# A change to a kernel

A Trainium2 kernel in raw Bass. Each change is traced through the code before it is run; then its result is given, and at the end why.

## The inputs

From the reference program:

~~~python
kernel_name = 'mk_prb_d1_jaxref_r8_4b669b'
~~~

The reference program's inputs, by name, type and shape:

~~~text
L0_attn_x: float32 [16, 512, 128]
L0_attn_W_qkv: float32 [128, 3072]
L0_attn_b_qkv: float32 [3072]
L0_attn_W_out: float32 [1024, 128]
L0_attn_b_out: float32 [128]
L0_ffn_wqkv: float32 [2, 128, 1536]
L0_ffn_q_scale: float32 [2, 64]
L0_ffn_k_scale: float32 [2, 64]
L0_ffn_wo: float32 [2, 512, 128]
L0_ffn_ln_g: float32 [2, 128]
L0_ffn_ln_b: float32 [2, 128]
L0_ffn_w1: float32 [2, 128, 682]
L0_ffn_b1: float32 [2, 682]
L0_ffn_w2: float32 [2, 341, 128]
L0_ffn_b2: float32 [2, 128]
~~~

## The kernel

This version passes the check below. Parts that the changes do not touch are left out, as marked.

~~~python
import itertools
import numpy as np
from contextlib import ExitStack
import concourse.bass as bass
from concourse import mybir
F32 = mybir.dt.float32
F32R = mybir.dt.float32r
BF16 = mybir.dt.bfloat16
ALU = mybir.AluOpType
ACT = mybir.ActivationFunctionType
AX = mybir.AxisListType
BATCH, SEQ, DIM = 16, 512, 128
P = 128
TILES = SEQ // P
HEAD = 64
HEADS = 16
PAIRS = HEADS * HEAD // P
WINDOW = 64
DEPTH = 2
LHEADS = 8
LPAIRS = LHEADS * HEAD // P
INNER = LHEADS * HEAD
HID = int(DIM * 4 * 2 / 3)
HID_CHUNKS = [(c, min(P, HID - c)) for c in range(0, HID, P)]
BAND = P + WINDOW
BLOCK = WINDOW
BLOCKS = SEQ // BLOCK
QK_SCALE = 8.0
EPS = 1e-5
MASK_ROW = 16000.0
MASK_CAUSAL = -5.0
MASK_BAND = -float(2.0 ** 110)
CAUSAL_AT = [0, 512, 1024, 896]
CAUSAL_USES = [(0, 512, [(0, 0)]), (512, 512, [(1, 0), (3, 384)]), (1024, 256, [(2, 0)])]
MAX_USES = [[(0, 0), (1, P)], [(2, 0)], [(3, 0)]]
A_ROUND = [("a_proj", 1), ("a_st", 0), ("a_ot", -1), ("a_max", 1), ("a_out", -1), ("a_pv", 0, 0),
           ("a_neg", 1), ("a_pv", 0, 1)]
F_ROUND = [("f_st", 0), ("f_max", 1), ("f_ot", -1), ("f_pv", 0, 0), ("f_neg", 1), ("f_pv", 0, 1)]
F_FRONT = [("f_q", 0), ("f_k", 0), ("f_v", 0), ("f_q", 1), ("f_qt", 0), ("f_k", 1), ("f_kt", 0), ("f_v", 1),
           ("f_q", 2), ("f_qt", 1), ("f_k", 2), ("f_kt", 1), ("f_v", 2), ("f_q", 3), ("f_qt", 2), ("f_k", 3), ("f_kt", 2),
           ("f_v", 3), ("f_qt", 3), ("f_kt", 3)]
RING = 8
def both(us):
    return [("pe", u, (), (2 * k, 2 * k + 1), ()) for k, u in enumerate(us)]
STEPS = {
# ... lines 46 to 66 left out
    "f_pv": [("pe", 0.64, (), (0,), ()), ("dve", 0.65, (0,), (), (0,))],
    "f_ot": [("pe", 0.46, (), (0,), ()), ("act", 0.62, (0,), (), (0,))],
    "f_wo": [("pe", 3.45, (), (0,), ()), ("dve", 1.45, (0,), (), (0,))],
    "f_mean": [("pe", 0.87, (), (0,), ()), ("act", 1.25, (0,), (), (0,))],
    "f_var": [("pe", 0.9, (), (0,), ()), ("dve", 0.15, (0,), (), (0,)), ("pool", 0.95, (1,), (), ())],
    "f_rep": [("pe", 1.0, (), (0,), ()), ("dve", 0.8, (0,), (), (0,)), ("act", 0.75, (1,), (), ())],
    "f_gate": [("pe", 0.9, (), (k,), ()) for k in range(3)] + [("act", us, (k,), (), (k,)) for k, us in enumerate((2.0, 0.7, 0.6))],
    "f_up": [("pe", 0.9, (), (0,), ()), ("dve", 0.78, (0,), (), (0,))],
    "f_down": [("pe", 2.6, (), (0,), ()), ("dve", 1.55, (0,), (), (0,))],
    "out": [("pe", 1.82, (), (0,), ()), ("dve", 0.75, (0,), (), (0,))]}
TILING = {"a_max": "rows", "a_st": "rows", "f_max": "rows", "f_st": "rows", "a_pv": "columns", "f_pv": "columns"}
CHANGE = 0.09
HOP = {"pe": 0.15, "act": 0.1, "dve": 0.15, "pool": 0.2, "sp": 0.1}
def rounds(steps, pairs, layer=()):
    return [(step[0], *layer, r + step[1], *step[2:]) for r in range(-1, pairs + 1) for step in steps
            if 0 <= r + step[1] < pairs]
def attention_round(r):
    out = []
    for step in A_ROUND:
        task = (step[0], r + step[1], *step[2:])
        if 0 <= task[1] < PAIRS:
            out.append(task)
            if task[0] == "a_proj" and task[1] % 2 == 0:
                out.append(("a_v", task[1] // 2, 0))
            elif task[0] == "a_max" and task[1] % 2 == 0:
                out.append(("a_v", task[1] // 2, 1))
    return out
def layer_tasks(l):
    start = [("norm",), ("f_first",)] if l == 0 else []
    tail = [(kind, l) for kind in ("f_wo", "f_mean", "f_var", "f_rep", "f_gate")] + [("f_up", l, j) for j in range(len(HID_CHUNKS))]
    return start + [(kind, l, t) for kind, t in F_FRONT] + rounds(F_ROUND, LPAIRS, (l,)) + tail + [("f_down", l)] + \
        ([("out",)] if l == DEPTH - 1 else [])
ATTENTION = [("xt",)] + [task for r in range(-1, PAIRS + 1) for task in attention_round(r)]
A_FRONT = ("xt", "a_proj", "a_v", "a_max", "a_neg")
STREAMS = [layer_tasks(0), layer_tasks(1), [task for task in ATTENTION if task[0] in A_FRONT],
           [task for task in ATTENTION if task[0] not in A_FRONT]]
LAST_UP = len(HID_CHUNKS) - 1
def pair_before(i, kind, p, *rest):
    return [(i, (kind, p, *rest), 0) if p >= 0 else (i - 1, (kind, p + PAIRS, *rest), 0)]
def needs(i, task):
    kind, at = task[0], task[1:]
# ... lines 108 to 111 left out
    if kind in ("a_max", "a_st"):
        return [(i, ("a_neg", *at), 99), (i, ("a_proj", *at), 99)] if kind == "a_st" else [(i, ("a_proj", *at), 99)]
    if kind in ("f_neg", "a_neg"):
        return [(i, (kind[:2] + "max", *at), 99)] + (pair_before(i, "a_st", at[0] - 2) if kind == "a_neg" else [])
    if kind in ("a_ot", "f_ot"):
        return [(i, (kind[:2] + "pv", *at, 1), 99)]
    if kind in ("f_qt", "f_kt"):
# ... lines 119 to 124 left out
        if at[1]:
            return [(i, ("f_k", at[0], at[1] - 1), 0)]
        return first + [(i + 1, ("f_k", 0, TILES - 1), 0) if at[0] else (i - 2, ("f_k", 1, TILES - 1), 0)]
    if kind == "f_mean":
        return [(i, ("f_wo", *at), 99), (i + 1, ("f_down", 0), 0) if at[0] else (i - 2, ("f_down", 1), 0)]
    if kind == "f_down":
        return [(i, ("f_up", at[0], LAST_UP), 99)] + ([] if at[0] else [(i - 1, ("f_wo", 1), 0)])
    return {
# ... lines 133 to 137 left out
        "f_k": lambda: [(i, ("f_q", *at), 0)],
        "f_st": lambda: [(i, ("f_neg", *at), 99)],
        "f_wo": lambda: [(i, ("f_ot", at[0], LPAIRS - 1), 99)],
        "f_var": lambda: [(i, ("f_mean", *at), 99)],
        "f_rep": lambda: [(i, ("f_var", *at), 99)],
        "f_gate": lambda: [(i, ("f_rep", *at), 99)],
        "f_up": lambda: [(i, ("f_gate", at[0]), 3 + at[1])],
        "xt": lambda: [(i, ("f_first",), 0), (i - 1, ("a_proj", PAIRS - 1), 1), (i - 1, ("a_v", PAIRS // 2 - 1, 1), 0)],
        "out": lambda: [(i, ("f_down", DEPTH - 1), 99), (i, ("a_out", PAIRS - 1), 99)]}.get(kind, lambda: [])()
def holds(kind, k):
    return {("f_q", 1): [("f_k", 3)], ("f_k", 1): [("f_q", 3)], ("f_q", 2): [("f_k", 5)], ("f_k", 2): [("f_q", 4)],
            ("f_q", 4): [("f_k", 6)], ("f_k", 5): [("f_q", 6)], ("f_q", 6): [("f_qt", 0)], ("f_k", 6): [("f_kt", 0)],
            ("a_st", 3): [("a_pv", 0)], ("f_st", 1): [("f_pv", 0)], ("a_ot", 1): [("a_out", 0)]}.get((kind, k), [])
LAST_OF = {kind: len(steps) - 1 for kind, steps in STEPS.items()}
CLAIMS = {kind: 1 + max((b for *_, claims, _ in steps for b in claims), default=-1) for kind, steps in STEPS.items()}
ON_PE = {kind: sum(us for engine, us, *_ in steps if engine == "pe") for kind, steps in STEPS.items()}
class Course:
    def __init__(self, idle, tiling, engines, slots, used, done, latest, at, before):
        self.tiling = tiling
        self.idle, self.engines, self.slots, self.used = idle, engines, slots, used
        self.done, self.latest, self.at, self.before = done, latest, at, before
# ... lines 159 to 161 left out
        for j, other, k in needs(i, task):
# ... lines 163 to 167 left out
        for k, (engine, us, after, claims, freed) in enumerate(STEPS[task[0]]):
# ... lines 169 to 184 left out
    def after(self, i, task, at, idle, engines, ends, read):
        slots = list(self.slots)
        for slot, t in read:
            slots[slot] = t
        done = {**self.done, (i, task): ends}
        done.pop((i - 3, task), None)
        return Course(idle, TILING.get(task[0]) if ON_PE[task[0]] else self.tiling, engines, slots, self.used + CLAIMS[task[0]], done, {**self.latest, task[0]: ends}, at,
                      (self.before, (i, task)))
# ... lines 193 to 216 left out
        for _, _, course, i, task, at, got in found:
# ... lines 218 to 226 left out
ORDER = least_idle(40, (0.0, 1.4, 1.1, 1.2), 0.2, 0.05)
PLACE = {event: k for k, event in enumerate(ORDER)}
assert len(PLACE) == len(ORDER) == BATCH * sum(len(part) for part in STREAMS)
def earlier(i, task, which):
    for k in range(PLACE[i, task] - 1, -1, -1):
        if which(ORDER[k][1]):
            return ORDER[k]
    return None, None
def before_it(i, task, other):
    return earlier(i, task, lambda t: t == other)[0]
def numbered(marks):
    return [(event, m) for event in ORDER for m in marks.get(event[1][0], ())]
class Signal:
    def __init__(self, sem, marks):
        self.sem = sem
        self.at = {name: k + 1 for k, name in enumerate(numbered(marks))}
    def now(self, i, task, mark):
        return self.at[(i, task), mark]
    def wait(self, engine, i, task, mark):
        if i is not None:
            engine.wait_ge(self.sem, self.now(i, task, mark))
class Ring:
    def __init__(self, banks, filled, read, marks):
        self.banks, self.filled, self.read = banks, filled, read
        n = len(banks)
        self.use = {name: (k % n, k // n + 1) for k, name in enumerate(numbered(marks))}
    def slot(self, i, task, mark):
        return self.use[(i, task), mark][0]
    def bank(self, i, task, mark):
        return self.banks[self.slot(i, task, mark)]
    def wait_filled(self, engine, i, task, mark):
        if i is not None:
            slot, n = self.use[(i, task), mark]
            engine.wait_ge(self.filled[slot], n)
    def wait_read(self, engine, i, task, mark):
        if i is not None:
            slot, n = self.use[(i, task), mark]
            engine.wait_ge(self.read[slot], n)
    def latest(self, i, task, uses):
        last = {}
        for other, mark in uses:
            j = before_it(i, task, other)
            slot, n = self.use[(j, other), mark]
            last[slot] = max(last.get(slot, 0), n)
        return last
    def wait_all_read(self, engine, i, task, uses):
        for slot, n in self.latest(i, task, uses).items():
            engine.wait_ge(self.read[slot], n)
    def claim(self, engine, i, task, mark, after=()):
        return self.claims(engine, i, task, [mark], after)[0]
    def claims(self, engine, i, task, marks, after=()):
        last = self.latest(i, task, after)
        for mark in marks:
            slot, n = self.use[(i, task), mark]
            last[slot] = max(last.get(slot, 0), n - 1)
        for slot, n in last.items():
            if n > 0:
                engine.wait_ge(self.read[slot], n)
        return [self.bank(i, task, mark) for mark in marks]
    def raise_filled(self, ins, i, task, mark):
        ins.then_inc(self.filled[self.slot(i, task, mark)], 1)
    def raise_read(self, ins, i, task, mark):
        ins.then_inc(self.read[self.slot(i, task, mark)], 1)
# ... lines 290 to 297 left out
    scale = base[None, :] ** power[:, None]
    scale = np.concatenate([scale, scale], axis=-1)
# ... lines 300 to 304 left out
def prenorm_attention_and_local_transformer(nc, x, W_qkv, b_qkv, W_out, b_out, wqkv, q_scale, k_scale,
                                            wo, ln_g, ln_b, w1, b1, w2, b2, rope, out):
    ctx = ExitStack()
    with ctx:
        def sb(name, shape, dt=F32):
            return ctx.enter_context(nc.sbuf_tensor(name, shape, dt))
        def sem(name):
            return ctx.enter_context(nc.semaphore(name))
# ... lines 313 to 320 left out
        lng, lnb = sb("lng", [P, DEPTH]), sb("lnb", [P, DEPTH])
# ... lines 322 to 324 left out
        ident = sb("ident", [P, P])
# ... lines 326 to 335 left out
        minus_first = sb("minus_first", [P, P], BF16)
        masked_first = sb("masked_first", [P, P], BF16)
        minus_half = sb("minus_half", [P, LHEADS])
        center = sb("center", [P, P])
        mean_of = sb("mean_of", [P, 2])
        x_res = sb("x_res", [P, TILES, DIM])
        x_rows = sb("x_rows", [P, TILES, DIM])
        xT = [sb(f"xT_{s}", [P, SEQ], F32R) for s in ("hi", "lo")]
        lT = sb("lT", [P, SEQ])
        resid = [sb(f"resid{k}", [P, SEQ + 1]) for k in range(3)]
        yT = sb("yT", [P, SEQ])
        stats = sb("stats", [P, TILES, 6])
        mv = sb("mv", [P, TILES, 2])
        var_eps = sb("var_eps", [P, TILES])
        rstd = sb("rstd", [P, TILES])
        lvar = sb("lvar", [P, TILES])
        lrstd = sb("lrstd", [P, TILES])
        Qa = [sb(f"Qa{b}", [P, SEQ]) for b in range(2)]
        Ka = [sb(f"Ka{b}", [P, SEQ]) for b in range(2)]
# ... lines 355 to 361 left out
        aT = sb("aT", [P, SEQ])[:, :]
# ... lines 363 to 382 left out
        squares, turn_a, turn_b, turned = (scratch[:, k] for k in range(4))
        ff = sb("ff", [P, 3, SEQ])
        gate = [ff[:, j] for j in range(3)]
        squared, centred, scaled = (ff[:, j] for j in range(3))
        out_a = yT[:, :].rearrange("p (t d) -> p t d", t=TILES)
        OfT = Qf
        GLU = sb("GLU", [P, len(HID_CHUNKS), SEQ])
        below = GLU[:, 0, :].bitcast(BF16)[:, 0:SEQ]
        banks = [ctx.enter_context(nc.psum_tensor(f"bank{k}", [P, 512], F32)) for k in range(8)]
        psum = Ring(banks[0:RING], [sem(f"bank{k}_filled") for k in range(RING)],
                    [sem(f"bank{k}_read") for k in range(RING)], dict(
            a_proj="qk", a_v="v", a_neg="m", a_ot="o", a_out="u", f_first="h", f_q="q", f_k="k", f_v="v", f_qt="q", f_kt="k", f_neg="m", f_ot="o",
            f_wo="w", f_mean="c", f_var="v", f_rep="r", f_gate=(0, 1, 2), f_up="a", f_down="w", out="t", xt="x",
            a_max=[(u, j) for u in range(3) for j in range(2)], f_max=[(u, j) for u in range(2) for j in range(2)],
            a_st=[(u, j) for u in range(3) for j in range(2)], f_st=[(0, j) for j in range(2)],
            a_pv="v", f_pv="v"))
        xt_ready = Signal(sem("xt_ready"), dict(xt="x"))
        lt_ready = Signal(sem("lt_ready"), dict(f_rep="h"))
        squares_ready = Signal(sem("squares_ready"), dict(f_q="q", f_k="k"))
        rec_ready = Signal(sem("rec_ready"), dict(a_pv="r", f_pv="r"))
        sums_ready = Signal(sem("sums_ready"), dict(f_q="q", f_k="k"))
        norm_ready = Signal(sem("norm_ready"), dict(norm="saen"))
        rstd_ready = Signal(sem("rstd_ready"), dict(f_var="p", norm="p"))
        clip_ready = Signal(sem("clip_ready"), dict(f_q="q", f_k="k"))
        rnorm_ready = Signal(sem("rnorm_ready"), dict(f_q="q", f_k="k"))
        turned_ready = {"q": Signal(sem("turned_q_ready"), dict(f_q="q")), "k": Signal(sem("turned_k_ready"), dict(f_k="k"))}
        qk_ready = Signal(sem("qk_ready"), dict(f_q="q", f_k="k"))
        x_loaded, x_again, stored = (sem(name) for name in ("x_loaded", "x_again", "stored"))
        params, consts, tables, halved = (sem(name) for name in ("params", "consts", "tables", "halved"))
# ... lines 412 to 417 left out
        HALF = [slice(j * HEAD, (j + 1) * HEAD) for j in range(2)]
        heads = lambda ap: ap.rearrange("p (h d) -> p h d", d=HEAD)
        tiles_of = lambda ap: ap.rearrange("p (t n) -> p t n", t=TILES)
# ... lines 421 to 424 left out
            def load(dst, row, done):
                sp.dma_start(dst, x[row].rearrange("a (t p) d -> p (a t) d", p=P)).then_inc(done, 16)
            def param(dst, src):
                nonlocal count
                sp.dma_start(dst, src, allow_slow_non_contiguous=True).then_inc(params, 16)
                count += 16
            def turn_tables(l):
                hh = HEAD // 2
                for kind in range(4):
                    sp.dma_start(rope_t[:, l, kind, :, :], rope[kind].rearrange("(t p) d -> p t d", p=P)).then_inc(rope_in[l], 16)
                for s, src in enumerate((q_scale, k_scale)):
                    for kind, at, n, frm in ((2 * s, 0, HEAD, 0), (2 * s + 1, 0, hh, hh), (2 * s + 1, hh, hh, 0)):
                        sp.dma_start(scales[:, l, kind, at:at + n],
                                     src[l:l + 1, frm:frm + n].broadcast_to([P, n])).then_inc(rope_in[l], 16)
            def weights(l):
                sp.dma_start(Lwo[l][:, :, :], wo[l].rearrange("(c p) n -> p c n", p=P)).then_inc(whole[l], 16)
                sp.dma_start(Lw1[l][:, :], w1[l]).then_inc(whole[l], 16)
                for j, (c, n) in enumerate(HID_CHUNKS):
                    sp.dma_start(Lw2[l][0:n, j, :], w2[l, c:c + n, :]).then_inc(whole[l], 16)
# ... lines 444 to 489 left out
        def _(pool):
            g = nc.gpsimd
            made = [0]
            def const(ins):
                made[0] += 1
                ins.then_inc(consts, 1)
                pool.wait_ge(consts, made[0])
            def select(m, compare, fill, base, pattern, by_row):
                const(g.affine_select(out=m, in_=m, compare_op=compare, fill=fill, base=base, pattern=pattern,
                                      channel_multiplier=by_row))
            def make_early():
                const(g.memset(ident[:, :], 0.0))
                select(ident[:, :], ALU.not_equal, 1.0, 0, [[-1, P]], 1)
                const(g.memset(minus_half[:, :], -0.5))
                for r in resid:
                    const(g.memset(r[:, :], 0.0))
                assert made[0] == EARLY
            def make_rest():
# ... lines 508 to 538 left out
                    const(g.memset(Va[b][:, :, :, HEAD:HEAD + 1], 1.0))
                for part in Vf:
                    const(g.memset(part[:, :, :, HEAD:HEAD + 1], 1.0))
                const(g.memset(center[:, :], -1.0 / DIM))
                select(center[:, :], ALU.not_equal, 1.0 - 1.0 / DIM, 0, [[-1, P]], 1)
                const(g.memset(mean_of[:, :], 1.0 / DIM))
                for b in range(2):
                    const(g.memset(neg[b][:, :, :], 0.0))
                    select(neg[b][:, :, :].rearrange("p t (j r) -> p (t j) r", j=2), ALU.is_ge, MASK_CAUSAL, 0, [[0, 2 * TILES], [-1, HEAD]], 1)
# ... lines 548 to 551 left out
            for i, task in ORDER:
# ... lines 553 to 555 left out
                if kind == "norm":
                    norm_ready.wait(pool, i, task, "e")
                    g.tensor_tensor(rstd[:, :], var_eps[:, :], minus_half[:, 0:TILES], ALU.pow).then_inc(rstd_ready.sem, 1)
                elif kind == "f_var":
                    psum.wait_read(pool, i, task, "v")
                    g.tensor_tensor(lrstd[:, :], lvar[:, :], minus_half[:, 0:TILES], ALU.pow).then_inc(rstd_ready.sem, 1)
                elif kind in ("f_q", "f_k"):
                    c = kind[2]
                    s = "qk".index(c)
                    j0, t0 = earlier(i, task, lambda t: t[0] in ("f_q", "f_k"))
                    qk_ready.wait(pool, j0, t0, j0 is not None and t0[0][2])
                    sums_ready.wait(pool, i, task, c)
                    g.tensor_scalar(ssc[:, :], ss[s][:, :], 1e-24, None, ALU.max).then_inc(clip_ready.sem, 1)
                    clip_ready.wait(pool, i, task, c)
                    g.tensor_tensor(rnorm[s][:, :], ssc[:, :], minus_half[:, :], ALU.pow).then_inc(rnorm_ready.sem, 1)
                    if c == "k":
                        psum.wait_read(pool, i, task, c)
                        g.tensor_tensor(turned, turn_a, turn_b, ALU.add).then_inc(turned_ready[c].sem, 1)
                    rnorm_ready.wait(pool, i, task, c)
# ... lines 575 to 581 left out
        def _(act):
            a = nc.scalar
            def alone(i, task, mark, dst, src, func=ACT.Copy, **kw):
                psum.wait_filled(act, i, task, mark)
                psum.raise_read(a.activation(dst, src, func, **kw), i, task, mark)
            for i, task in ORDER:
# ... lines 588 to 668 left out
                elif kind in ("f_qt", "f_kt"):
                    _, l, t = task
                    c = kind[2]
                    if i == 0 and l == 1 and t == 0:
                        act.wait_ge(split_lo, WPIECES)
                        act.wait_ge(tables, 4 * DEPTH)
                    j0, t0 = earlier(i, task, lambda t: t == ("f_wo", l))
                    psum.wait_filled(act, j0, t0, "w")
                    alone(i, task, c, (Qf if c == "q" else Kf)[l][:, :, t * P:(t + 1) * P],
                          psum.bank(i, task, c)[:, :].rearrange("p (c n) -> p c n", n=P))
                elif kind == "f_ot":
                    alone(i, task, "o", OfT[task[1]][:, task[2], :], psum.bank(i, task, "o")[:, :])
                elif kind == "f_mean":
                    j0, t0 = earlier(i, task, lambda t: t[0] == "f_up" and t[2] == LAST_UP)
                    psum.wait_read(act, j0, t0, "a")
                    psum.wait_filled(act, i, task, "c")
                    a.activation(centred, psum.bank(i, task, "c")[:, :], ACT.Copy)
                    psum.raise_read(a.activation(squared, psum.bank(i, task, "c")[:, :], ACT.Square), i, task, "c")
                elif kind == "f_rep":
                    l = task[1]
                    if i == 0:
                        act.wait_ge(params, PARAMS)
                    j0, t0 = earlier(i, task, lambda t: t[0] == "f_up" and t[2] == LAST_UP)
                    psum.wait_filled(act, j0, t0, "a")
                    psum.wait_read(act, i, task, "r")
                    a.activation(lT[:, :], scaled, ACT.Identity, bias=lnb[:, l:l + 1]).then_inc(lt_ready.sem, 1)
                elif kind == "f_gate":
                    l = task[1]
                    lt_ready.wait(act, i, ("f_rep", l), "h")
                    for j, (_, m) in enumerate(HID_CHUNKS):
                        psum.wait_filled(act, i, task, j)
                        psum.raise_read(a.activation(gate[j][0:m, :], psum.bank(i, task, j)[0:m, :], ACT.Gelu,
                                                     bias=b1s[0:m, l, 1, j:j + 1]), i, task, j)
        @block.vector
        def _(dve):
            v = nc.vector
            def turned_tables(l):
                dve.wait_ge(rope_in[l], 16 * 10)
                for kind in range(4):
                    v.tensor_tensor(rope_t[:, l, kind], rope_t[:, l, kind],
                                    scales[:, l, kind:kind + 1, :].broadcast_to([P, TILES, HEAD]), ALU.mult).then_inc(tables, 1)
                dve.wait_ge(tables, 4 * (l + 1))
            def token_norm(i, task, src):
# ... lines 712 to 714 left out
                ins.then_inc(norm_ready.sem, 1)
                norm_ready.wait(dve, i, task, "s")
                for t in range(TILES):
                    ins = v.bn_aggr(mv[:, t, :], stats[:, t, :])
                ins.then_inc(norm_ready.sem, 1)
                norm_ready.wait(dve, i, task, "a")
                v.tensor_scalar(var_eps[:, :], mv[:, :, 1], EPS, None, ALU.add).then_inc(norm_ready.sem, 1)
                rstd_ready.wait(dve, i, task, "p")
                for t in range(TILES):
                    ins = v.tensor_scalar(src[:, t, :], src[:, t, :], mv[:, t, 0:1], rstd[:, t:t + 1],
                                          ALU.subtract, ALU.mult)
                ins.then_inc(norm_ready.sem, 1)
            for i, task in ORDER:
                kind = task[0]
                if kind == "norm":
                    dve.wait_ge(x_loaded, 16 * i + 16)
                    psum.wait_filled(dve, before_it(i, task, ("xt",)), ("xt",), "x")
                    token_norm(i, task, x_res)
                elif kind == "xt":
# ... lines 734 to 788 left out
                elif kind in ("f_q", "f_k"):
# ... lines 790 to 797 left out
                    def table(term, a, b):
                        return rope_t[:, l, 2 * s + term, t, a:b].unsqueeze(1).broadcast_to([P, LHEADS, b - a])
# ... lines 800 to 809 left out
                    if c == "q":
                        j0, t0 = earlier(i, task, lambda t: t[0] == "f_k")
                        qk_ready.wait(dve, j0, t0, "k")
                        psum.wait_read(dve, i, task, c)
                        v.tensor_tensor(turned, turn_a, turn_b, ALU.add).then_inc(turned_ready[c].sem, 1)
                elif kind == "f_wo":
                    l = task[1]
                    psum.wait_filled(dve, i, task, "w")
                    bank, src, dst = psum.bank(i, task, "w"), resid[l], resid[2 * l]
                    v.tensor_tensor(dst[HALF[0], 0:SEQ], bank[HALF[0], :], src[HALF[0], 0:SEQ], ALU.add)
                    psum.raise_read(v.tensor_tensor(dst[HALF[1], 1:SEQ + 1], bank[HALF[1], :], src[HALF[1], 1:SEQ + 1],
                                                    ALU.add), i, task, "w")
                elif kind == "f_var":
                    psum.wait_filled(dve, i, task, "v")
                    psum.raise_read(v.tensor_scalar(
                        lvar[:, :], psum.bank(i, task, "v")[:, 0:2 * TILES].rearrange("p (t n) -> p t n", n=2)[:, :, 0],
                        EPS, None, ALU.add), i, task, "v")
                elif kind == "f_rep":
                    l = task[1]
                    if i == 0:
                        dve.wait_ge(params, PARAMS)
                    psum.wait_read(dve, i, ("f_mean", l), "c")
                    psum.wait_filled(dve, i, task, "r")
                    psum.raise_read(v.scalar_tensor_tensor(scaled, centred, lng[:, l:l + 1], psum.bank(i, task, "r")[:, :],
                                                           ALU.mult, ALU.mult), i, task, "r")
                elif kind == "f_up":
                    _, l, j = task
                    m = HID_CHUNKS[j][1]
                    if j == 0:
                        j0, t0 = earlier(i, task, lambda t: t[0] == "f_down")
                        psum.wait_filled(dve, j0, t0, "w")
                    psum.wait_read(dve, i, ("f_gate", l), j)
                    psum.wait_filled(dve, i, task, "a")
                    psum.raise_read(v.scalar_tensor_tensor(GLU[0:m, j, :], psum.bank(i, task, "a")[0:m, :],
# ... lines 844 to 857 left out
                elif kind == "a_out":
                    p = task[1]
                    if p == 0:
                        if i == 0:
                            dve.wait_ge(params, PARAMS)
                        other = ("a_out", PAIRS - 1)
                        psum.wait_read(dve, before_it(i, task, other), other, "u")
                        psum.wait_filled(dve, i, task, "u")
                        psum.raise_read(v.tensor_scalar(aT_sum, psum.bank(i, task, "u")[:, :], bout[:, 0:1], None, ALU.add), i, task, "u")
                    else:
                        other = ("a_out", p - 1)
                        psum.wait_read(dve, before_it(i, task, other), other, "u")
                        if p == PAIRS - 1:
                            psum.wait_filled(dve, before_it(i, task, ("out",)), ("out",), "t")
                        psum.wait_filled(dve, i, task, "u")
                        psum.raise_read(v.tensor_tensor(aT if p == PAIRS - 1 else aT_sum, psum.bank(i, task, "u")[:, :], aT_sum, ALU.add), i, task, "u")
                elif kind == "out":
                    dve.wait_ge(x_again, 16 * i + 16)
                    psum.wait_filled(dve, i, task, "t")
                    psum.raise_read(v.tensor_tensor(out_a, tiles_of(psum.bank(i, task, "t")), x_rows[:, :, :], ALU.add), i,
                                    task, "t")
        @block.tensor
        def _(pe):
            mm = nc.tensor.matmul
            pe.wait_ge(consts, EARLY)
            def product(dst, left, right):
                mm(dst, left[0], right[0], start=True, stop=False)
                mm(dst, left[1], right[0], start=False, stop=False)
                return mm(dst, left[0], right[1], start=False, stop=True)
            def transposes(i, task, mark, src, after=()):
                bank = psum.claim(pe, i, task, mark, after)
                for t in range(TILES):
                    ins = nc.tensor.transpose(bank[:, t * P:(t + 1) * P], src(t), ident[:, :])
                psum.raise_filled(ins, i, task, mark)
            def tile(t):
                return slice(t * P, (t + 1) * P)
            def leading(ap):
                return ap.bitcast(BF16).rearrange("p (n two) -> p n two", two=2)[:, :, 1]
            for i, task in ORDER:
# ... lines 897 to 918 left out
                elif kind == "a_max":
                    p = task[1]
                    psum.wait_all_read(pe, i, task, [(("a_proj", p), m) for m in "qk"])
                    Q, K = leading(Qa[p % 2][:, :]), leading(Ka[p % 2][:, :])
# ... lines 923 to 1015 left out
                elif kind == "f_pv":
# ... lines 1017 to 1021 left out
                    for b in range(BLOCKS):
                        t = b // 2
                        V = (Vf if b % 2 else V_shifted)[l]
# ... lines 1025 to 1058 left out
                elif kind in ("f_qt", "f_kt"):
                    c = kind[2]
                    qk_ready.wait(pe, i, (kind[:3], *task[1:]), c)
                    transposes(i, task, c, lambda t: qkn["qk".index(c)][:, tile(t)])
                elif kind == "f_wo":
# ... lines 1064 to 1067 left out
                    for c in range(LPAIRS):
                        ins = mm(bank[:, :], Lwo[l][:, c, :], OfT[l][:, c, :], start=(c == 0), stop=(c == LPAIRS - 1))
                    psum.raise_filled(ins, i, task, "w")
                elif kind == "f_mean":
                    l = task[1]
                    bank = psum.claim(pe, i, task, "c", [(("f_wo", l), "w")])
                    psum.raise_filled(mm(bank[:, :], center[:, :], resid[2 * l][:, 0:SEQ], start=True, stop=True), i, task, "c")
                elif kind == "f_var":
                    bank = psum.claim(pe, i, task, "v", [(("f_mean", task[1]), "c")])
                    for t in range(TILES):
                        ins = mm(bank[:, 2 * t:2 * t + 2], squared[:, tile(t)], mean_of[:, :], start=True, stop=True)
                    psum.raise_filled(ins, i, task, "v")
                elif kind == "f_rep":
                    rstd_ready.wait(pe, i, ("f_var", task[1]), "p")
                    bank = psum.claim(pe, i, task, "r")
                    for t in range(TILES):
                        ins = mm(bank[:, tile(t)], lrstd[:, t:t + 1].broadcast_to([P, P]), ident[:, :], start=True, stop=True)
                    psum.raise_filled(ins, i, task, "r")
                elif kind == "f_gate":
                    l = task[1]
                    lt_ready.wait(pe, i, ("f_rep", l), "h")
                    for j, (c, m) in enumerate(HID_CHUNKS):
                        bank = psum.claim(pe, i, task, j)
                        psum.raise_filled(mm(bank[0:m, :], Lw1[l][:, HID + c:HID + c + m], lT[:, :], start=True, stop=True), i, task, j)
                elif kind == "f_up":
                    _, l, j = task
# ... lines 1094 to 1100 left out
                        ins = mm(bank[:, :], Lw2[l][0:m, j, :], GLU[0:m, j, :], start=(j == 0), stop=(j == LAST_UP))
                    psum.raise_filled(ins, i, task, "w")
                elif kind == "out":
                    other = ("a_out", PAIRS - 1)
                    psum.wait_read(pe, before_it(i, task, other), other, "u")
                    bank = psum.claim(pe, i, task, "t", [(("f_down", DEPTH - 1), "w")])
                    for t in range(TILES):
                        mm(bank[:, tile(t)], aT[:, tile(t)], ident[:, :], start=True, stop=False)
                        ins = mm(bank[:, tile(t)], yT[:, tile(t)], ident[:, :], start=False, stop=True)
                    psum.raise_filled(ins, i, task, "t")
PARAMS = 16 * (4 + DEPTH * 2 * len(HID_CHUNKS))
CONSTS = 54
HALVED = 16 * 10
WPIECES = 3 * HEADS * HEAD // SEQ
PIECE = 3 * HEADS * HEAD // 2
EARLY = 3 + 3
WHOLE = [16 * (3 - l + len(HID_CHUNKS)) for l in range(DEPTH)]
_INS = ["L0_attn_x", "L0_attn_W_qkv", "L0_attn_b_qkv", "L0_attn_W_out", "L0_attn_b_out", "L0_ffn_wqkv",
        "L0_ffn_q_scale", "L0_ffn_k_scale", "L0_ffn_wo", "L0_ffn_ln_g", "L0_ffn_ln_b", "L0_ffn_w1", "L0_ffn_b1",
        "L0_ffn_w2", "L0_ffn_b2"]
def kernel(**inputs):
# ... lines 1122 to 1127 left out
    for name in _INS:
        a = _np.ascontiguousarray(inputs[name])
        arrays[f"in_{name}"] = a
        args.append(nc.dram_tensor(f"in_{name}", a.shape, _mybir.dt.from_np(a.dtype), kind="ExternalInput").ap())
    rope = rope_tables()
    arrays["in_rope"] = rope
    args.append(nc.dram_tensor("in_rope", rope.shape, _mybir.dt.float32, kind="ExternalInput").ap())
    out = nc.dram_tensor("out_0", (BATCH, SEQ, DIM), _mybir.dt.float32, kind="ExternalOutput").ap()
# ... lines 1136 to 1139 left out
~~~

## The check

Each version is built for the chip and then run in the instruction-level simulator with its race detector on. The run must end, and the outputs must be finite and agree with the reference within bounds. A version can fail by a data race, a semaphore race, a deadlock, NaN or inf, wrong values, a read of memory that it has not written, or a refusal by the build. The simulator fills memory that was never written with NaN and refuses most reads of bytes that still belong to an earlier tile. The race detector takes semaphore waits and drains, with what follows from them, as order. Queue order serves between TensorE's matmuls and transposes, except in the row-tile case below; on another engine it does not order a compute instruction's write after an earlier compute instruction's read, whatever the distance. It also counts as data races, when nothing orders them, two engines on one PSUM bank and 32-partition quadrant, reads included; two matmuls from different row tiles of one tiling mode into one bank and quadrant; and two Pool instructions in which different Q7 cores both read or both write the same 16 partitions, the cores being counted from each operand's start partition. A wait on an engine's compute instruction covers its earlier compute instructions. Most reads of SBUF or PSUM bytes last written under another tensor's name are refused, padding included.

## Change 1, to the kernel above

~~~diff
--- before.py
+++ after.py
@@ -67,13 +67,12 @@
     "f_pv": [("pe", 0.64, (), (0,), ()), ("dve", 0.65, (0,), (), (0,))],
     "f_ot": [("pe", 0.46, (), (0,), ()), ("act", 0.62, (0,), (), (0,))],
     "f_wo": [("pe", 3.45, (), (0,), ()), ("dve", 1.45, (0,), (), (0,))],
-    "f_mean": [("pe", 0.87, (), (0,), ()), ("act", 1.25, (0,), (), (0,))],
-    "f_var": [("pe", 0.9, (), (0,), ()), ("dve", 0.15, (0,), (), (0,)), ("pool", 0.95, (1,), (), ())],
-    "f_rep": [("pe", 1.0, (), (0,), ()), ("dve", 0.8, (0,), (), (0,)), ("act", 0.75, (1,), (), ())],
+    "f_rows": [("pe", 0.46, (), (0,), ()), ("dve", 2.05, (0,), (), ()), ("pool", 1.0, (1,), (), ()), ("dve", 1.4, (2,), (), (0,))],
+    "f_back": [("pe", 0.46, (), (0,), ()), ("act", 0.8, (0,), (), (0,))],
     "f_gate": [("pe", 0.9, (), (k,), ()) for k in range(3)] + [("act", us, (k,), (), (k,)) for k, us in enumerate((2.0, 0.7, 0.6))],
     "f_up": [("pe", 0.9, (), (0,), ()), ("dve", 0.78, (0,), (), (0,))],
     "f_down": [("pe", 2.6, (), (0,), ()), ("dve", 1.55, (0,), (), (0,))],
-    "out": [("pe", 1.82, (), (0,), ()), ("dve", 0.75, (0,), (), (0,))]}
+    "out": [("dve", 0.72, (), (), ()), ("pe", 0.46, (0,), (0,), ()), ("dve", 0.72, (1,), (), (0,))]}
 TILING = {"a_max": "rows", "a_st": "rows", "f_max": "rows", "f_st": "rows", "a_pv": "columns", "f_pv": "columns"}
 CHANGE = 0.09
 HOP = {"pe": 0.15, "act": 0.1, "dve": 0.15, "pool": 0.2, "sp": 0.1}
@@ -93,7 +92,7 @@
     return out
 def layer_tasks(l):
     start = [("norm",), ("f_first",)] if l == 0 else []
-    tail = [(kind, l) for kind in ("f_wo", "f_mean", "f_var", "f_rep", "f_gate")] + [("f_up", l, j) for j in range(len(HID_CHUNKS))]
+    tail = [(kind, l) for kind in ("f_wo", "f_rows", "f_back", "f_gate")] + [("f_up", l, j) for j in range(len(HID_CHUNKS))]
     return start + [(kind, l, t) for kind, t in F_FRONT] + rounds(F_ROUND, LPAIRS, (l,)) + tail + [("f_down", l)] + \
         ([("out",)] if l == DEPTH - 1 else [])
 ATTENTION = [("xt",)] + [task for r in range(-1, PAIRS + 1) for task in attention_round(r)]
@@ -125,7 +124,7 @@
         if at[1]:
             return [(i, ("f_k", at[0], at[1] - 1), 0)]
         return first + [(i + 1, ("f_k", 0, TILES - 1), 0) if at[0] else (i - 2, ("f_k", 1, TILES - 1), 0)]
-    if kind == "f_mean":
+    if kind == "f_rows":
         return [(i, ("f_wo", *at), 99), (i + 1, ("f_down", 0), 0) if at[0] else (i - 2, ("f_down", 1), 0)]
     if kind == "f_down":
         return [(i, ("f_up", at[0], LAST_UP), 99)] + ([] if at[0] else [(i - 1, ("f_wo", 1), 0)])
@@ -138,9 +137,8 @@
         "f_k": lambda: [(i, ("f_q", *at), 0)],
         "f_st": lambda: [(i, ("f_neg", *at), 99)],
         "f_wo": lambda: [(i, ("f_ot", at[0], LPAIRS - 1), 99)],
-        "f_var": lambda: [(i, ("f_mean", *at), 99)],
-        "f_rep": lambda: [(i, ("f_var", *at), 99)],
-        "f_gate": lambda: [(i, ("f_rep", *at), 99)],
+        "f_back": lambda: [(i, ("f_rows", *at), 99)],
+        "f_gate": lambda: [(i, ("f_back", *at), 99)],
         "f_up": lambda: [(i, ("f_gate", at[0]), 3 + at[1])],
         "xt": lambda: [(i, ("f_first",), 0), (i - 1, ("a_proj", PAIRS - 1), 1), (i - 1, ("a_v", PAIRS // 2 - 1, 1), 0)],
         "out": lambda: [(i, ("f_down", DEPTH - 1), 99), (i, ("a_out", PAIRS - 1), 99)]}.get(kind, lambda: [])()
@@ -336,8 +334,6 @@
         minus_first = sb("minus_first", [P, P], BF16)
         masked_first = sb("masked_first", [P, P], BF16)
         minus_half = sb("minus_half", [P, LHEADS])
-        center = sb("center", [P, P])
-        mean_of = sb("mean_of", [P, 2])
         x_res = sb("x_res", [P, TILES, DIM])
         x_rows = sb("x_rows", [P, TILES, DIM])
         xT = [sb(f"xT_{s}", [P, SEQ], F32R) for s in ("hi", "lo")]
@@ -348,6 +344,8 @@
         mv = sb("mv", [P, TILES, 2])
         var_eps = sb("var_eps", [P, TILES])
         rstd = sb("rstd", [P, TILES])
+        lstats = sb("lstats", [P, TILES, 6])
+        lmv = sb("lmv", [P, TILES, 2])
         lvar = sb("lvar", [P, TILES])
         lrstd = sb("lrstd", [P, TILES])
         Qa = [sb(f"Qa{b}", [P, SEQ]) for b in range(2)]
@@ -383,7 +381,7 @@
         squares, turn_a, turn_b, turned = (scratch[:, k] for k in range(4))
         ff = sb("ff", [P, 3, SEQ])
         gate = [ff[:, j] for j in range(3)]
-        squared, centred, scaled = (ff[:, j] for j in range(3))
+        lrows = ff[:, 0].rearrange("p (t d) -> p t d", t=TILES)
         out_a = yT[:, :].rearrange("p (t d) -> p t d", t=TILES)
         OfT = Qf
         GLU = sb("GLU", [P, len(HID_CHUNKS), SEQ])
@@ -392,17 +390,18 @@
         psum = Ring(banks[0:RING], [sem(f"bank{k}_filled") for k in range(RING)],
                     [sem(f"bank{k}_read") for k in range(RING)], dict(
             a_proj="qk", a_v="v", a_neg="m", a_ot="o", a_out="u", f_first="h", f_q="q", f_k="k", f_v="v", f_qt="q", f_kt="k", f_neg="m", f_ot="o",
-            f_wo="w", f_mean="c", f_var="v", f_rep="r", f_gate=(0, 1, 2), f_up="a", f_down="w", out="t", xt="x",
+            f_wo="w", f_rows="c", f_back="h", f_gate=(0, 1, 2), f_up="a", f_down="w", out="t", xt="x",
             a_max=[(u, j) for u in range(3) for j in range(2)], f_max=[(u, j) for u in range(2) for j in range(2)],
             a_st=[(u, j) for u in range(3) for j in range(2)], f_st=[(0, j) for j in range(2)],
             a_pv="v", f_pv="v"))
         xt_ready = Signal(sem("xt_ready"), dict(xt="x"))
-        lt_ready = Signal(sem("lt_ready"), dict(f_rep="h"))
+        rows_ready = Signal(sem("rows_ready"), dict(f_rows="saen"))
+        sum_ready = Signal(sem("sum_ready"), dict(out="y"))
         squares_ready = Signal(sem("squares_ready"), dict(f_q="q", f_k="k"))
         rec_ready = Signal(sem("rec_ready"), dict(a_pv="r", f_pv="r"))
         sums_ready = Signal(sem("sums_ready"), dict(f_q="q", f_k="k"))
         norm_ready = Signal(sem("norm_ready"), dict(norm="saen"))
-        rstd_ready = Signal(sem("rstd_ready"), dict(f_var="p", norm="p"))
+        rstd_ready = Signal(sem("rstd_ready"), dict(f_rows="p", norm="p"))
         clip_ready = Signal(sem("clip_ready"), dict(f_q="q", f_k="k"))
         rnorm_ready = Signal(sem("rnorm_ready"), dict(f_q="q", f_k="k"))
         turned_ready = {"q": Signal(sem("turned_q_ready"), dict(f_q="q")), "k": Signal(sem("turned_k_ready"), dict(f_k="k"))}
@@ -539,9 +538,6 @@
                     const(g.memset(Va[b][:, :, :, HEAD:HEAD + 1], 1.0))
                 for part in Vf:
                     const(g.memset(part[:, :, :, HEAD:HEAD + 1], 1.0))
-                const(g.memset(center[:, :], -1.0 / DIM))
-                select(center[:, :], ALU.not_equal, 1.0 - 1.0 / DIM, 0, [[-1, P]], 1)
-                const(g.memset(mean_of[:, :], 1.0 / DIM))
                 for b in range(2):
                     const(g.memset(neg[b][:, :, :], 0.0))
                     select(neg[b][:, :, :].rearrange("p t (j r) -> p (t j) r", j=2), ALU.is_ge, MASK_CAUSAL, 0, [[0, 2 * TILES], [-1, HEAD]], 1)
@@ -556,8 +552,8 @@
                 if kind == "norm":
                     norm_ready.wait(pool, i, task, "e")
                     g.tensor_tensor(rstd[:, :], var_eps[:, :], minus_half[:, 0:TILES], ALU.pow).then_inc(rstd_ready.sem, 1)
-                elif kind == "f_var":
-                    psum.wait_read(pool, i, task, "v")
+                elif kind == "f_rows":
+                    rows_ready.wait(pool, i, task, "e")
                     g.tensor_tensor(lrstd[:, :], lvar[:, :], minus_half[:, 0:TILES], ALU.pow).then_inc(rstd_ready.sem, 1)
                 elif kind in ("f_q", "f_k"):
                     c = kind[2]
@@ -678,23 +674,17 @@
                           psum.bank(i, task, c)[:, :].rearrange("p (c n) -> p c n", n=P))
                 elif kind == "f_ot":
                     alone(i, task, "o", OfT[task[1]][:, task[2], :], psum.bank(i, task, "o")[:, :])
-                elif kind == "f_mean":
-                    j0, t0 = earlier(i, task, lambda t: t[0] == "f_up" and t[2] == LAST_UP)
-                    psum.wait_read(act, j0, t0, "a")
-                    psum.wait_filled(act, i, task, "c")
-                    a.activation(centred, psum.bank(i, task, "c")[:, :], ACT.Copy)
-                    psum.raise_read(a.activation(squared, psum.bank(i, task, "c")[:, :], ACT.Square), i, task, "c")
-                elif kind == "f_rep":
+                elif kind == "f_back":
                     l = task[1]
                     if i == 0:
                         act.wait_ge(params, PARAMS)
                     j0, t0 = earlier(i, task, lambda t: t[0] == "f_up" and t[2] == LAST_UP)
                     psum.wait_filled(act, j0, t0, "a")
-                    psum.wait_read(act, i, task, "r")
-                    a.activation(lT[:, :], scaled, ACT.Identity, bias=lnb[:, l:l + 1]).then_inc(lt_ready.sem, 1)
+                    alone(i, task, "h", lT[:, :], psum.bank(i, task, "h")[:, :], ACT.Identity, scale=lng[:, l:l + 1], bias=lnb[:, l:l + 1])
                 elif kind == "f_gate":
                     l = task[1]
-                    lt_ready.wait(act, i, ("f_rep", l), "h")
+                    j0, t0 = earlier(i, task, lambda t: t[0] == "f_up" and t[2] == LAST_UP)
+                    psum.wait_read(act, j0, t0, "a")
                     for j, (_, m) in enumerate(HID_CHUNKS):
                         psum.wait_filled(act, i, task, j)
                         psum.raise_read(a.activation(gate[j][0:m, :], psum.bank(i, task, j)[0:m, :], ACT.Gelu,
@@ -724,6 +714,27 @@
                     ins = v.tensor_scalar(src[:, t, :], src[:, t, :], mv[:, t, 0:1], rstd[:, t:t + 1],
                                           ALU.subtract, ALU.mult)
                 ins.then_inc(norm_ready.sem, 1)
+            def token_stats(i, task, mark):
+                bank = tiles_of(psum.bank(i, task, mark)[:, :])
+                j0, t0 = earlier(i, task, lambda t: t[0] == "f_rows")
+                rows_ready.wait(dve, j0, t0, "n")
+                psum.wait_filled(dve, i, task, mark)
+                for t in range(TILES):
+                    ins = v.bn_stats(lstats[:, t, :], bank[:, t, :])
+                ins.then_inc(rows_ready.sem, 1)
+                rows_ready.wait(dve, i, task, "s")
+                for t in range(TILES):
+                    ins = v.bn_aggr(lmv[:, t, :], lstats[:, t, :])
+                ins.then_inc(rows_ready.sem, 1)
+                rows_ready.wait(dve, i, task, "a")
+                v.tensor_scalar(lvar[:, :], lmv[:, :, 1], EPS, None, ALU.add).then_inc(rows_ready.sem, 1)
+                j0, t0 = earlier(i, task, lambda t: t[0] == "f_back")
+                psum.wait_filled(dve, j0, t0, "h")
+                rstd_ready.wait(dve, i, task, "p")
+                for t in range(TILES):
+                    ins = v.tensor_scalar(lrows[:, t, :], bank[:, t, :], lmv[:, t, 0:1], lrstd[:, t:t + 1],
+                                          ALU.subtract, ALU.mult)
+                ins.then_inc(rows_ready.sem, 1)
             for i, task in ORDER:
                 kind = task[0]
                 if kind == "norm":
@@ -819,19 +830,8 @@
                     v.tensor_tensor(dst[HALF[0], 0:SEQ], bank[HALF[0], :], src[HALF[0], 0:SEQ], ALU.add)
                     psum.raise_read(v.tensor_tensor(dst[HALF[1], 1:SEQ + 1], bank[HALF[1], :], src[HALF[1], 1:SEQ + 1],
                                                     ALU.add), i, task, "w")
-                elif kind == "f_var":
-                    psum.wait_filled(dve, i, task, "v")
-                    psum.raise_read(v.tensor_scalar(
-                        lvar[:, :], psum.bank(i, task, "v")[:, 0:2 * TILES].rearrange("p (t n) -> p t n", n=2)[:, :, 0],
-                        EPS, None, ALU.add), i, task, "v")
-                elif kind == "f_rep":
-                    l = task[1]
-                    if i == 0:
-                        dve.wait_ge(params, PARAMS)
-                    psum.wait_read(dve, i, ("f_mean", l), "c")
-                    psum.wait_filled(dve, i, task, "r")
-                    psum.raise_read(v.scalar_tensor_tensor(scaled, centred, lng[:, l:l + 1], psum.bank(i, task, "r")[:, :],
-                                                           ALU.mult, ALU.mult), i, task, "r")
+                elif kind == "f_rows":
+                    token_stats(i, task, "c")
                 elif kind == "f_up":
                     _, l, j = task
                     m = HID_CHUNKS[j][1]
@@ -867,11 +867,14 @@
                     else:
                         other = ("a_out", p - 1)
                         psum.wait_read(dve, before_it(i, task, other), other, "u")
-                        if p == PAIRS - 1:
-                            psum.wait_filled(dve, before_it(i, task, ("out",)), ("out",), "t")
                         psum.wait_filled(dve, i, task, "u")
                         psum.raise_read(v.tensor_tensor(aT if p == PAIRS - 1 else aT_sum, psum.bank(i, task, "u")[:, :], aT_sum, ALU.add), i, task, "u")
                 elif kind == "out":
+                    other = ("a_out", PAIRS - 1)
+                    psum.wait_read(dve, before_it(i, task, other), other, "u")
+                    other = ("f_down", DEPTH - 1)
+                    psum.wait_read(dve, i, other, "w")
+                    v.tensor_tensor(yT[:, :], yT[:, :], aT, ALU.add).then_inc(sum_ready.sem, 1)
                     dve.wait_ge(x_again, 16 * i + 16)
                     psum.wait_filled(dve, i, task, "t")
                     psum.raise_read(v.tensor_tensor(out_a, tiles_of(psum.bank(i, task, "t")), x_rows[:, :, :], ALU.add), i,
@@ -1068,26 +1071,16 @@
                     for c in range(LPAIRS):
                         ins = mm(bank[:, :], Lwo[l][:, c, :], OfT[l][:, c, :], start=(c == 0), stop=(c == LPAIRS - 1))
                     psum.raise_filled(ins, i, task, "w")
-                elif kind == "f_mean":
+                elif kind == "f_rows":
                     l = task[1]
-                    bank = psum.claim(pe, i, task, "c", [(("f_wo", l), "w")])
-                    psum.raise_filled(mm(bank[:, :], center[:, :], resid[2 * l][:, 0:SEQ], start=True, stop=True), i, task, "c")
-                elif kind == "f_var":
-                    bank = psum.claim(pe, i, task, "v", [(("f_mean", task[1]), "c")])
-                    for t in range(TILES):
-                        ins = mm(bank[:, 2 * t:2 * t + 2], squared[:, tile(t)], mean_of[:, :], start=True, stop=True)
-                    psum.raise_filled(ins, i, task, "v")
-                elif kind == "f_rep":
-                    rstd_ready.wait(pe, i, ("f_var", task[1]), "p")
-                    bank = psum.claim(pe, i, task, "r")
-                    for t in range(TILES):
-                        ins = mm(bank[:, tile(t)], lrstd[:, t:t + 1].broadcast_to([P, P]), ident[:, :], start=True, stop=True)
-                    psum.raise_filled(ins, i, task, "r")
+                    transposes(i, task, "c", lambda t: resid[2 * l][:, tile(t)], [(("f_wo", l), "w")])
+                elif kind == "f_back":
+                    rows_ready.wait(pe, i, ("f_rows", task[1]), "n")
+                    transposes(i, task, "h", lambda t: lrows[:, t, :])
                 elif kind == "f_gate":
                     l = task[1]
-                    lt_ready.wait(pe, i, ("f_rep", l), "h")
                     for j, (c, m) in enumerate(HID_CHUNKS):
-                        bank = psum.claim(pe, i, task, j)
+                        bank = psum.claim(pe, i, task, j, [(("f_back", l), "h")])
                         psum.raise_filled(mm(bank[0:m, :], Lw1[l][:, HID + c:HID + c + m], lT[:, :], start=True, stop=True), i, task, j)
                 elif kind == "f_up":
                     _, l, j = task
@@ -1101,15 +1094,10 @@
                         ins = mm(bank[:, :], Lw2[l][0:m, j, :], GLU[0:m, j, :], start=(j == 0), stop=(j == LAST_UP))
                     psum.raise_filled(ins, i, task, "w")
                 elif kind == "out":
-                    other = ("a_out", PAIRS - 1)
-                    psum.wait_read(pe, before_it(i, task, other), other, "u")
-                    bank = psum.claim(pe, i, task, "t", [(("f_down", DEPTH - 1), "w")])
-                    for t in range(TILES):
-                        mm(bank[:, tile(t)], aT[:, tile(t)], ident[:, :], start=True, stop=False)
-                        ins = mm(bank[:, tile(t)], yT[:, tile(t)], ident[:, :], start=False, stop=True)
-                    psum.raise_filled(ins, i, task, "t")
+                    sum_ready.wait(pe, i, task, "y")
+                    transposes(i, task, "t", lambda t: yT[:, tile(t)])
 PARAMS = 16 * (4 + DEPTH * 2 * len(HID_CHUNKS))
-CONSTS = 54
+CONSTS = 51
 HALVED = 16 * 10
 WPIECES = 3 * HEADS * HEAD // SEQ
 PIECE = 3 * HEADS * HEAD // 2
~~~

### Trace

1. The hunks, in the diff's order.
- STEPS: `f_mean`, `f_var`, `f_rep` become `f_rows` (one bank, freed by its fourth part, on DVE) and `f_back` (one bank, freed by ACT). `out` becomes DVE, PE, DVE.
- `layer_tasks` and `needs`: the tail is now `f_wo, f_rows, f_back, f_gate`; dependencies are renamed.
- SBUF: `center` and `mean_of` go; `lstats` and `lmv` come; `lrows` is a view of `ff[:, 0]`.
- Ring marks: `f_rows="c"`, `f_back="h"`. Signals: `rows_ready` ("saen"), `sum_ready` ("y"); `rstd_ready` is keyed on `f_rows`; `lt_ready` goes.
- Pool: three constants go; the `pow` for `lrstd` waits on `rows_ready` "e".
- ACT: `f_mean` goes; `f_back` writes `lT` from PSUM; `f_gate` waits on the earlier `f_up`.
- DVE: `token_stats` is added; `f_var` and `f_rep` go; `a_out` loses its wait on `out`; `out` adds `aT` into `yT`.
- PE: `f_rows`, `f_back` and `out` are transposes; `f_gate` claims after `f_back`. `CONSTS` goes from 54 to 51.

2. Constants. Each `const(...)` raises `made` by one, and `select` calls `const`. The removed lines are a memset, a select and a memset, so 3, and 54 - 3 = 51. `EARLY` counts one memset, one select, one memset and three `resid` memsets, which is 6 and untouched. Space shrinks: `center` was 512 bytes per partition, and the new tensors take 96 + 32.

3. Signal counts. `rows_ready` numbers four marks per `f_rows` in ORDER. The first task has s=1, a=2, e=3, n=4, the second 5 to 8, the thirty-second 125 to 128. All increments are on DVE in the order s, a, e, n, with a wait between each and the next, except that "n" is awaited by the next `f_rows` through `rows_ready.wait(dve, j0, t0, "n")`. Pool waits for "e" and PE for "n". No two increments can be confused.

4. Is any small buffer of `token_stats` overwritten too early? `lstats` and `lmv` were last read before the previous "n", which is awaited at the top. `lvar` was last read by Pool, and the previous task waited `rstd_ready` "p" afterwards. `lrstd` is written by Pool after the present "e", which follows the previous "n". All of these have a wait.

5. `lrows` shares `ff[:, 0]` with `gate[0]`. The earlier reader of `gate[0]` is DVE's `f_up`. Queue order alone would not serve for a write after a read there, but `rows_ready.wait(dve, i, task, "s")` covers all earlier DVE instructions before the write. The earlier PE reader of `lrows` is covered by `psum.wait_filled(dve, j0, t0, "h")`. In the other direction, ACT writes `gate[0]` after a gate matmul is filled, and that matmul follows the transposes of `lrows` on PE. `gate[1]` and `gate[2]` are guarded by `psum.wait_read(act, j0, t0, "a")`.

6. `lT`: ACT writes it after the last earlier `f_up` is filled, so its PE readers have finished. PE reads it after `psum.claim(pe, i, task, j, [(("f_back", l), "h")])`, which waits for ACT's `raise_read` in `alone`. With `scale=lng` and `bias=lnb`, ACTIVATE forms scale * in + bias, as the ScalarE page of the Trainium skill states, and [P,1] operands are allowed for both.

7. Removed DVE wait `dve.wait_ge(params, PARAMS)` in `f_rep`. Could `f_up` read its bias before the load? DVE's `f_up` has `psum.wait_read(dve, i, ("f_gate", l), j)`, and ACT raises that after its own `params` wait in `f_back` at i = 0. The order carries over. Bias uses in `a_proj` are in lines left out.

8. Removed wait in `a_out`: `aT` is now read by DVE in `out`, not by PE. After the add, the same task waits `psum.wait_filled(dve, i, task, "t")`. PE fills "t" only after `sum_ready`, so that wait covers the add's read before any later DVE write of `aT`. The write of `out_a`, which is `yT`, follows the transposes through the same wait. The add itself follows `f_down` and the last `a_out` by their read waits. Whether ORDER keeps `out(i)` ahead of the next last `a_out` rests on left-out lines of `needs`.

9. Operands. The transposes are fp32, 128x128, into 512 columns of one 2 KiB bank. `bn_stats` and `tensor_scalar` have one tensor input in PSUM, and `lmv` and `lrstd` are both fp32 [P,1]. These are legal. Every value has the layout its reader wants: tokens on partitions for the statistics, features again after `f_back`.

10. Ring accounting, mark by mark: each use needs one `raise_filled` and one `raise_read`.
- `f_back` "h": filled in `transposes`, read raised in `alone`.
- `out` "t": filled in `transposes`, read raised in the last DVE line of `out`.
- `f_rows` "c": filled in `transposes`. On DVE the branch is only `token_stats(i, task, "c")`.

Inside `token_stats` the four increments all go to `rows_ready.sem`; the last is `ins.then_inc(rows_ready.sem, 1)` after the PSUM-reading `tensor_scalar`. Before, `f_mean` had `psum.raise_read(..., i, task, "c")` on ACT. ACT now has no `f_rows` branch, and Pool raises only `rstd_ready`.

Does some other line free the bank? STEPS says that the fourth part frees bank 0, but that only feeds the scheduling model; no semaphore comes from it. No added line raises `self.read` for "c".

11. Following it. Let the first `f_rows` be use n of slot s. All earlier uses of s have raised `read[s]` to n-1, so its own claim passes. After its DVE part, `read[s]` is still n-1. The next claimant of s is use n+1, and `claims` computes `last[slot] = n` and issues `engine.wait_ge(self.read[slot], n)` on PE. The only increment that could reach n is the missing one, since later uses of s raise it only after that claim.

The ring has 8 slots in rotation, so this is the eighth use after it. Even within the same layer, `f_back` takes 1, `f_gate` 3, `f_up` 3 and `f_down` 1: eight uses, so the return to s comes no later than `f_down(0)` of that batch, and sooner with attention uses between. PE is stuck there, then ACT, DVE and Pool wait for banks that are never filled. The stop is in the first batches, long before the thirty-second `f_rows`.

12. Weighing. Buffers, signals, constants and operands are closed in steps 2 to 9. The missing `raise_read` for "c" is certain on every schedule, since each slot is reused. It blocks rather than races, because the claimant waits and never overwrites the bank. The forecast is a hang on the first reuse of the bank that `f_rows` took.

Verdict before the run: it deadlocks (chance of passing: 3 in 100).

### Result

The version deadlocked.

~~~text
DeadlockException: Deadlock detected!
simulate(): machine quiescent with 20 timeline(s) still parked — deadlock:
  core 0 I-10747: parked on SemWait { wait: SyncWait { sync_type: semaphore, id: 107, ant_name: Some("bank7_filled"), wait_mode: sem_ge_imm, wait_value: Some(28), wait_reg: None }, receive_overhead_ns: 7 }
  core 0 I-122: parked on SemWait { wait: SyncWait { sync_type: semaphore, id: 101, ant_name: Some("bank1_filled"), wait_mode: sem_ge_imm, wait_value: Some(30), wait_reg: None }, receive_overhead_ns: 0 }
  core 0 I-22288: parked on SemWait { wait: SyncWait { sync_type: semaphore, id: 111, ant_name: Some("bank3_read"), wait_mode: sem_ge_imm, wait_value: Some(27), wait_reg: None }, receive_overhead_ns: 29 }
  core 0 I-3320: parked on SemWait { wait: SyncWait { sync_type: semaphore, id: 103, ant_name: Some("bank3_filled"), wait_mode: sem_ge_imm, wait_value: Some(28), wait_reg: None }, receive_overhead_ns: 8 }
[cut]
~~~

## Trying a fix

Steps 10 and 11 found it: `bank3_read` at 27 is the wait of use 28, and `bank3_filled` at 28 is that use, never filled. The shown message is cut. The repair must raise "c" on the last bank read; that ring count can replace mark "n".

~~~diff
--- before.py
+++ after.py
@@ -396,5 +396,5 @@
             a_pv="v", f_pv="v"))
         xt_ready = Signal(sem("xt_ready"), dict(xt="x"))
-        rows_ready = Signal(sem("rows_ready"), dict(f_rows="saen"))
+        rows_ready = Signal(sem("rows_ready"), dict(f_rows="sae"))
         sum_ready = Signal(sem("sum_ready"), dict(out="y"))
         squares_ready = Signal(sem("squares_ready"), dict(f_q="q", f_k="k"))
@@ -718,5 +718,5 @@
                 bank = tiles_of(psum.bank(i, task, mark)[:, :])
                 j0, t0 = earlier(i, task, lambda t: t[0] == "f_rows")
-                rows_ready.wait(dve, j0, t0, "n")
+                psum.wait_read(dve, j0, t0, mark)
                 psum.wait_filled(dve, i, task, mark)
                 for t in range(TILES):
@@ -735,5 +735,5 @@
                     ins = v.tensor_scalar(lrows[:, t, :], bank[:, t, :], lmv[:, t, 0:1], lrstd[:, t:t + 1],
                                           ALU.subtract, ALU.mult)
-                ins.then_inc(rows_ready.sem, 1)
+                psum.raise_read(ins, i, task, mark)
             for i, task in ORDER:
                 kind = task[0]
@@ -1076,5 +1076,5 @@
                     transposes(i, task, "c", lambda t: resid[2 * l][:, tile(t)], [(("f_wo", l), "w")])
                 elif kind == "f_back":
-                    rows_ready.wait(pe, i, ("f_rows", task[1]), "n")
+                    psum.wait_read(pe, i, ("f_rows", task[1]), "c")
                     transposes(i, task, "h", lambda t: lrows[:, t, :])
                 elif kind == "f_gate":
~~~

The last `tensor_scalar` now frees the bank, and its read count also tells PE that `lrows` is whole and the next `f_rows` that the small buffers are free. `rows_ready` drops to three marks, matching its three increments. Later increments of a slot follow its next claim, so the waits do not race. The main risk is a fault in the new `out` or in left-out lines that the early stop hid, such as the ordering of `aT` or `yT`. Chance of passing: 85 in 100.

The patched version passed the check.

The run confirms that the raised "c" ends the deadlock and that no second fault was hidden for the check; the patched version was not run on a chip. The patch cures the fault. The "c" increment sits on the instruction that carried "n", so the two replaced waits order the same events and no overlap is given up. It gives up only the mark "n" of `rows_ready`. No hunk was tested alone.

## Why change 1 failed

The deciding rule is in the code of `Ring`: `claims` makes use n+1 of a slot wait until `self.read[slot]` reaches n, and only `raise_read` increments that semaphore. Before the change, ACT's `Square` activation in `f_mean`, the last reader of "c", carried that increment.

A chip would hang too, since no instruction makes the awaited increment; the Trainium skill's page on debugging hangs lists unsatisfiable semaphore waits as a cause (not run).

The trace in hindsight. The forecast of a deadlock was right. Step 10 decided it by pairing each new or changed ring mark with its `raise_filled` and `raise_read`. The count of eight uses in step 11, a full turn of the ring, holds.

Step 11 goes beyond the printed code in "ACT, DVE and Pool wait for banks that are never filled", as far as Pool goes. The printed Pool lines wait on signals such as `rows_ready` and `sums_ready` and on `psum.wait_read`, but part of the Pool loop is left out and the shown message names no engines. What Pool waited for is therefore not shown; the deadlock does not depend on it.

Step 8 rested on left-out lines of `needs`, and step 7 on unprinted bias uses. The patched version leaves those parts alone and passes, which settles both doubts for the check.

To carry over. When tasks that hold a bank of a counted ring are merged or moved to another engine, pair every ring mark with one `raise_filled` and one `raise_read`. An increment of another semaphore on the last reader, or a "freed" entry in a scheduling table, does not free the bank.
